# A change to a kernel

A Trainium2 kernel in raw Bass. Each change is traced through the code before it is run; then its result is given, and at the end why.

## The inputs

From the reference program:

~~~python
kernel_name = 'mk_gnn_resnorm_d2_gnn_r32_5546b2'
~~~

The reference program's inputs, by name, type and shape:

~~~text
x: float32 [3125, 128]
src: int32 [53125]
dst: int32 [53125]
edge_type_8: int32 [53125]
L0_gnn_W_w: float32 [8, 128, 128]
L0_gnn_W_al: float32 [8, 128, 128]
L0_gnn_W_ar: float32 [8, 128, 128]
L0_gnn_W_res: float32 [128, 128]
L0_gnn_b_res: float32 [128]
L1_gnn_W1: float32 [128, 128]
L1_gnn_b1: float32 [128]
L1_gnn_g1: float32 [128]
L1_gnn_be1: float32 [128]
L1_gnn_W2: float32 [128, 128]
L1_gnn_b2: float32 [128]
L1_gnn_g2: float32 [128]
L1_gnn_be2: float32 [128]
L1_gnn_W3: float32 [128, 128]
L1_gnn_b3: float32 [128]
~~~

## The kernel

This version passes the check below. Parts that the changes do not touch are left out, as marked.

~~~python
import concourse.bass as bass
from concourse import mybir
from contextlib import ExitStack, contextmanager
import numpy as np
F32 = mybir.dt.float32
F16 = mybir.dt.float16
I32 = mybir.dt.int32
ALU = mybir.AluOpType
ACT = mybir.ActivationFunctionType
AX = mybir.AxisListType
P = 128
N = 3125
F = 128
# ... lines 14 to 16 left out
NB = (N + P - 1) // P
LAST = N - (NB - 1) * P
NPAD = NB * P
# ... lines 20 to 25 left out
CH = 448
NCH = 7
DW = NCH * CH
# ... lines 29 to 33 left out
GW = 16
GB = P // GW
NG = DW // GW
GH = NG // 2
# ... lines 38 to 50 left out
OHS = 6
AHS = 4
S1 = 17
S2 = 21
# ... lines 55 to 74 left out
def window_masks():
    gb = (np.arange(ER) * EW * N) // (E * GW) - 3
    g = np.arange(NG + 1)
    m = np.zeros((ER, NTHR + 1, NG + 1), np.float16)
# ... lines 79 to 82 left out
class Chain:
    def __init__(self, eng, sem):
        self.eng, self.sem, self.n, self.at = eng, sem, 0, 0
# ... lines 86 to 90 left out
    def rounds(self, first, last, per):
        n0 = self.n
        with self.eng.Fori(first, last) as i:
# ... lines 94 to 97 left out
        self.at = 0
def build(nc, x, src, dst, etype, W_w, W_res, b_res, W1, b1, g1, be1, W2, b2, g2, be2, W3, b3, const, masks, out):
    ctx = ExitStack()
    with ctx:
        def sb(name, shape, dt):
            return ctx.enter_context(nc.sbuf_tensor(name, shape, dt))
        def sem(name):
            return ctx.enter_context(nc.semaphore(name))
        table = nc.dram_tensor("node_table", (NPAD, T * 2 * F), F16, kind="Internal").ap()
# ... lines 107 to 112 stand in the diff
        ident16 = sb("ident16", [P, P], F16)
        ones = sb("ones", [P, P], F32)
        eps = sb("eps", [P, 1], F32)
        iota16 = sb("iota16", [P, KW], F16)
        Wc = sb("Wc", [P, 3, F], F32)
        cols = sb("cols", [P, 7], F32)
        scl = sb("scl", [P, 16], F32)
        row_col = sb("row_col", [P, TB * NB], I32)
        rel_col = sb("rel_col", [P, KT], F32)
        lo_col = sb("lo_col", [P, GT, NG], F16)
        key_col = sb("key_col", [P, GT, NG], F16)
        disC = sb("disC", [P, NB], F32)
# ... lines 125 to 130 left out
        mv = sb("mv", [P, 4, 2], F32)
        sd = sb("sd", [P, 8], F32)
        gs = sb("gs", [P, 2], F32)
        mx = sb("mx", [P, 8], F32)
        Yhl = sb("Yhl", [P, NB, 2 * P], F16)
        U = sb("U", [P, 8 * F], F32)
        def u(a, n=1):
            return U[:, a * F:(a + n) * F]
        w1t, w2t, w3t, w4t, xs1, rs1, ob1, hb1 = (u(a) for a in range(8))
        R = sb("R", [P, 6400], F32)
        S = R[:, 0:NPAD]
        disB = R[:, NPAD:2 * NPAD]
# ... lines 143 to 148 left out
        A = sb("A", [P, NB, DW], F16)
        Aflat = A[:, :, :].rearrange("p s d -> p (s d)")
        taken = [0]
        def early(n, dt=F32, parts=P):
            a = taken[0]
            taken[0] += n
            assert taken[0] * 2 <= NB * DW
# ... lines 156 to 162 left out
        mask16 = early((NTHR + 1) * (NG + 1) // 2)[0:ER].bitcast(F16)
# ... lines 164 to 190 left out
        iota = early(DW)
        onehot_ = early(2 * DW)
# ... lines 193 to 198 left out
        acc = ctx.enter_context(nc.psum_tensor("acc", [P, NCH, 512], F32))
        pst = ctx.enter_context(nc.psum_tensor("pst", [P, 4, P], F32))
# ... lines 201 to 232 left out
        s_pass = sem("s_pass")
        block = ctx.enter_context(nc.Block())
        def blk(c):
            return bass.ds(c * P, P)
        def over_blocks(eng, body):
            with eng.Fori(0, ROUNDS) as i:
# ... lines 239 to 245 left out
        def chunk(c):
            return bass.ds(c * CH, CH)
# ... lines 248 to 273 left out
        gS = early(NPAD)
        gB = early(NPAD)
# ... lines 276 to 282 left out
        def agg_pool(pool, q):
            name, k = stages[q]
            rows = table_rows if name == "l0" else y_dram
            with pool.Fori(0, k // 2) as i:
                for b in range(2):
                    pool.wait_ge(g_isl, base_g[q] + i * 2 + b + 1)
                    pool.wait_ge(g_mm, base_mm[q] + i * 2 + b + 1)
                    pool.sem_inc(s_pass, 1)
                    pool.indirect_dma_start(out=(gath16 if name == "l0" else gath)[:, b, :], out_offset=None, in_=rows[:, :],
                                            in_offset=bass.IndirectOffsetOnAxis(ap=islot[:, b:b + 1], axis=0)
                                            ).then_inc(g_ga[b], 16)
        def agg_dve(dve, q):
            name, k = stages[q]
            def tiles(i):
                for b in range(2):
                    if name != "deg":
# ... lines 299 to 301 left out
                        nc.vector.tensor_copy(islot[:, b:b + 1], col[:, bass.ds(i * 2 + b, 1)]).then_inc(g_isl, 1)
                    dve.wait_ge(g_mm, base_mm[q] + i * 2 + b + 1)
                    nc.vector.tensor_scalar((onehot16 if name == "l0" else onehot)[:, b, :], iota, dst_col[:, bass.ds(i * 2 + b, 1)], None,
                                            ALU.is_equal).then_inc(g_oh, 1)
            tiles(0)
            with dve.Fori(1, k // 2) as i:
                tiles(i)
        def agg_pe(pe, q):
            name, k = stages[q]
            if q:
                pe.wait_ge(g_drain, NCH * q)
            for c in range(NCH):
                m = nc.tensor.matmul(acc[:, c, 0:CH], zero, iota[:, 0:CH], start=True, stop=False,
                                     skip_group_check=True)
                if c >= NCH - 2:
                    m.then_inc(g_mm, 1)
            with pe.Fori(0, k // 2) as i:
                for b in range(2):
# ... lines 320 to 324 left out
                    else:
                        parts, hot = [ones[:] if name == "deg" else gath[:, b, :]], onehot
                    for lhs in parts:
                        for c in range(NCH):
                            m = nc.tensor.matmul(acc[:, c, 0:CH], lhs, hot[:, b, c * CH:(c + 1) * CH],
# ... lines 330 to 333 left out
        def general_sp(sp):
            for b in range(RING):
                sp.sem_inc(g_st[b], 16)
            def residual(first, l0):
                def body(c, i, b):
                    sp.wait_ge(g_used, first + c + 1)
                    rows = LAST if isinstance(c, int) else P
                    if l0:
                        sp.dma_start(xs[0:rows, b, :], x[bass.ds(c * P, rows), :]).then_inc(g_res[b], 16)
# ... lines 343 to 346 left out
            def result(stage, dram):
                def body(c, i, b):
                    sp.wait_ge(g_blk, NB * stage + c + 1)
                    rows = LAST if dram is out and isinstance(c, int) else P
                    sp.dma_start(dram[bass.ds(c * P, rows), :], ob[0:rows, b, :]).then_inc(g_st[b], 16)
# ... lines 352 to 367 left out
        def general_pool(pool):
# ... lines 369 to 373 left out
            nc.gpsimd.iota(iota, pattern=[[1, DW]], base=0, channel_multiplier=0,
# ... lines 375 to 380 left out
        def general_act(act):
            act.wait_ge(g_const, 1)
            agg_done(act, 0)
            for c in range(NCH):
                nc.scalar.activation(gB[:, chunk(c)], acc[:, c, 0:CH], ACT.Sqrt).then_inc(g_drain, 1)
            def copy_block(stage, func, bias=None, scale=None):
                def body(c, i, b):
                    act.wait_ge(g_tr, NB * stage + c + 1)
                    act.sem_inc(s_pass, 1)
                    kw = {} if bias is None else dict(bias=bias, scale=scale)
                    nc.scalar.activation(hb[:, b, :], gS[:, blk(c)], func, **kw).then_inc(g_hb, 1)
                return body
            def dis_block(c, i, b):
                act.wait_ge(g_tr, c + 1)
                act.sem_inc(s_pass, 1)
                nc.scalar.copy(hb[:, b, :], gB[:, blk(c)]).then_inc(g_hb, 1)
# ... lines 397 to 400 left out
            for c in range(NCH):
                nc.scalar.activation(gS[:, chunk(c)], acc[:, c, 0:CH], ACT.Copy, scale=scl[:, 8:9]).then_inc(g_drain, 1)
            act.wait_ge(g_drain, 2 * NCH)
            first = copy_block(1, ACT.Copy)
            def l0_block(c, i, b):
# ... lines 406 to 409 left out
                nc.scalar.activation(sd[:, 0:1], mv[:, 0, 1:2], ACT.Sqrt, bias=eps[:], scale=1.0).then_inc(g_var, 1)
                act.wait_ge(g_tr2, c + 1)
                act.sem_inc(s_pass, 1)
                nc.scalar.copy(gS[:, blk(c)], pst[:, 2 + b % 2, :]).then_inc(g_back, 1)
# ... lines 414 to 417 left out
            for j in range(4):
                if j == 0:
                    body = copy_block(2 + j, ACT.Copy)
# ... lines 421 to 427 left out
                if j < 2:
                    for c in range(NCH):
                        act.wait_ge(g_drain, NCH * (2 + j) + c + 1)
                        nc.scalar.activation(gS[:, chunk(c)], gS[:, chunk(c)], ACT.Identity,
                                             bias=cols[:, 3 * j:3 * j + 1], scale=1.0).then_inc(g_bias, 1)
                    act.wait_ge(g_var, nvar + 1)
                    nc.scalar.activation(sd[:, 0:1], mv[:, 0, 1:2], ACT.Sqrt, bias=eps[:], scale=1.0).then_inc(g_var, 1)
                    nvar += 2
                else:
                    act.wait_ge(g_drain, NCH * (3 + j))
            first = copy_block(6, ACT.Identity, cols[:, 6:7], 1.0)
            def fin_block(c, i, b):
                first(c, i, b)
                act.wait_ge(g_var, nvar + c * 2 + 1)
                nc.scalar.activation(sd[:, 0:1], mv[:, 0, 1:2], ACT.Sqrt, bias=eps[:], scale=1.0).then_inc(g_var, 1)
            act.wait_ge(g_tr, RING + NB * 6)
            over_blocks(act, fin_block)
        def general_dve(dve):
            vq = Chain(dve, g_vq)
            dve.sem_inc(g_used, RING)
            dve.sem_inc(g_blk2, 1)
# ... lines 449 to 455 left out
            dve.wait_ge(g_drain, NCH)
            nc.vector.reciprocal(gB, gB).then_inc(g_dis, 1)
            def dis_block(c, i, b):
                dve.wait_ge(g_tr, RING + c + 1)
                nc.vector.tensor_copy(disC[:, bass.ds(c, 1)], pst[:, b % 2, 0:1]).then_inc(g_blk2, 1)
            over_blocks(dve, dis_block)
            agg_dve(dve, 1)
            def norm(c, nv):
                vq.step(nc.vector.bn_stats(bst[:, 0, :], w3t))
                dve.sem_inc(s_pass, 1)
                nc.vector.bn_aggr(mv[:, 0, :], bst[:, 0, :]).then_inc(g_var, 1)
                dve.wait_ge(g_var, nv + c * 2 + 2)
                vq.step(nc.vector.reciprocal(sd[:, 1:2], sd[:, 0:1]))
            def write_out(c, b, stored, nblk):
                dve.wait_ge(g_st[b], stored)
                nc.vector.tensor_scalar(ob[:, b, :], w3t, mv[:, 0, 0:1], sd[:, 1:2], ALU.subtract,
                                        ALU.mult).then_inc(g_blk, 1)
                dve.wait_ge(g_blk, nblk + c + 1)
            def l0_block(c, i, b):
                dve.wait_ge(g_tr, RING + NB + c + 1)
                dve.wait_ge(g_res[b], 32 * i + 32)
                vq.step(nc.vector.tensor_tensor(w4t, pst[:, b % 2, :], rs[:, b, :], ALU.add))
                nc.vector.tensor_scalar(w1t, w4t, 0.0, None, ALU.min).then_inc(g_exp, 1)
                vq.step(nc.vector.scalar_tensor_tensor(w3t, w4t, 0.0, xs[:, b, :], ALU.max, ALU.add))
                dve.sem_inc(g_used, 1)
# ... lines 481 to 489 left out
            for j in range(4):
                def y_block(c, i, b):
                    dve.wait_ge(g_tr, RING + NB * (2 + j) + c + 1)
                    dve.wait_ge(g_st[b], 16 * ((j + 1) * rounds_of(b) + i) + 16)
                    nc.vector.tensor_scalar(ob[:, b, :], pst[:, b % 2, :], disC[:, bass.ds(c, 1)], None,
                                            ALU.mult).then_inc(g_blk, 1)
# ... lines 496 to 498 left out
                for c in range(NCH):
                    nc.vector.tensor_tensor(gS[:, chunk(c)], acc[:, c, 0:CH], gB[:, chunk(c)],
                                            ALU.mult).then_inc(g_drain, 1)
                if j < 2:
                    for c in range(NCH):
                        dve.wait_ge(g_bias, NCH * j + c + 1)
                        w = min(N, (c + 1) * CH) - c * CH
                        v = nc.vector.bn_stats(bst[:, c, :], gS[:, c * CH:c * CH + w])
                    vq.step(v)
                    nc.vector.bn_aggr(mv[:, 0, :], bst[:, 0:NCH, :].rearrange("p c s -> p (c s)")).then_inc(g_var, 1)
# ... lines 509 to 511 left out
            def fin_block(c, i, b):
                dve.wait_ge(g_tr, RING + NB * 6 + c + 1)
                dve.wait_ge(g_res[b], 32 * rounds_of(b) + 16 * i + 16)
                vq.step(nc.vector.tensor_tensor(w3t, pst[:, b % 2, :], xs[:, b, :], ALU.add))
                dve.sem_inc(g_used, 1)
# ... lines 517 to 522 left out
        def general_pe(pe):
            for j in range(2):
                for b in range(EB):
                    m = nc.tensor.transpose(acc[:, j, b * ER:(b + 1) * ER], e_f[0:ER, j, b * P:(b + 1) * P],
                                            ident[0:ER, 0:ER])
# ... lines 528 to 531 left out
            pe.sem_inc(g_tr, RING)
            def dis_block(c, i, b):
                pe.wait_ge(g_hb, c + 1)
                pe.wait_ge(g_blk2, c + 1)
                nc.tensor.transpose(pst[:, b % 2, :], hb[:, b, :], ident[:]).then_inc(g_tr, 1)
# ... lines 537 to 539 left out
            def l0_block(c, i, b):
                pe.wait_ge(g_hb, NB + c + 1)
                nc.tensor.transpose(pst[:, b % 2, :], hb[:, b, :], ident[:]).then_inc(g_tr, 1)
                pe.wait_ge(g_blk, c + 1)
                nc.tensor.transpose(pst[:, 2 + b % 2, :], ob[:, b, :], ident[:]).then_inc(g_tr2, 1)
            over_blocks(pe, l0_block)
            pe.wait_ge(g_back, NB)
            for j in range(4):
                def y_block(c, i, b):
                    pe.wait_ge(g_hb, NB * (2 + j) + c + 1)
                    pe.wait_ge(g_blk, NB * (j + 1) + c)
                    nc.tensor.matmul(pst[:, b % 2, :], hb[:, b, :], Wc[:, min(j, 2), :], start=True,
# ... lines 552 to 554 left out
            def fin_block(c, i, b):
                pe.wait_ge(g_hb, NB * 6 + c + 1)
                pe.wait_ge(g_blk, NB * 5 + c)
                nc.tensor.transpose(pst[:, b % 2, :], hb[:, b, :], ident[:]).then_inc(g_tr, 1)
            over_blocks(pe, fin_block)
        def batch_norm(vq, j):
            vq.step(nc.vector.reciprocal(sd[:, 1:2], sd[:, 0:1]))
            vq.step(nc.vector.tensor_tensor(gs[:, 0:1], sd[:, 1:2], cols[:, 3 * j + 1:3 * j + 2], ALU.mult))
            vq.step(nc.vector.tensor_tensor(sd[:, 1:2], mv[:, 0, 0:1], gs[:, 0:1], ALU.mult))
            return nc.vector.tensor_tensor(gs[:, 1:2], cols[:, 3 * j + 2:3 * j + 3], sd[:, 1:2], ALU.subtract)
        def power_scale(vq, rows, at, n, times=None):
            b = small[:, 12:12 + n]
            vq.step(nc.vector.reduce_max(b, rows, axis=AX.X))
            if times is not None:
                vq.step(nc.vector.tensor_scalar(b, b, times, None, ALU.mult))
            vq.step(nc.vector.tensor_scalar(b, b, 1e-30, None, ALU.max))
            vq.step(nc.vector.tensor_scalar(b.bitcast(I32), b.bitcast(I32), 0x7F800000, None, ALU.bitwise_and))
            vq.step(nc.vector.tensor_scalar(scl[:, 8 + at:8 + at + n], b, 2.0 ** -14, None, ALU.mult))
# ... lines 573 to 581 left out
        k_av = sem("k_av")
        k_acc = sem("k_acc")
        k_ldm = sem("k_ldm")
        k_used = sem("k_used")
        k_z = sem("k_z")
        k_ex = sem("k_ex")
        k_var = sem("k_var")
        k_sq = sem("k_sq")
        k_ob = sem("k_ob")
        k_x1s = sem("k_x1s")
        k_tx = sem("k_tx")
        k_hbx = sem("k_hbx")
# ... lines 594 to 599 stand in the diff
        k_jf = sem("k_jf")
        k_dcc = sem("k_dcc")
        k_ch = sem("k_ch")
        k_se = sem("k_se")
        k_bv = sem("k_bv")
        k_bs = sem("k_bs")
        k_bn = sem("k_bn")
        k_mx = sem("k_mx")
        k_x1l = sem("k_x1l")
# ... lines 609 to 611 left out
        k_fs = sem("k_fs")
        k_fm = sem("k_fm")
        k_fo = sem("k_fo")
        k_out = [sem(f"k_out{b}") for b in range(2)]
        islot_q = sb("islot_q", [P, TB], I32)
        HALF = MARGIN
        L0B = 7 - 1
        NGR = (NB + 3) // 4
        NJ = 1 + (NB - 1) // 4
# ... lines 621 to 626 stand in the diff
        wabs = sb("wabs", [P, F], F32)
        wf = Aflat[:, DW:DW + 4 * 512].bitcast(F32).rearrange("p (a w) -> p a w", a=2)
        of = Aflat[:, 2 * DW:2 * DW + 4 * 512].bitcast(F32).rearrange("p (a w) -> p a w", a=2)
        mvf = sb("mvf", [P, 2, 4, 2], F32)
        sdf = sb("sdf", [P, 2, 4], F32)
        def batches(last):
            return BATCH[:2] if last else BATCH
        def tiles_of(last, q):
            a, e = batches(last)[q]
            return a, min(e, KT - TB * (NB - 1)) if last else e
        def over_rounds(eng, body):
            body(0, True, False)
            with eng.Fori(1, NB - 1) as j:
# ... lines 640 to 643 left out
        def bank(b):
            return b if isinstance(b, int) else bass.ds(b, 1)
        def quick_pool(pool):
            pool.wait_ge(s_idx, 1)
            def gathers(j, first, last):
                for q in range(len(batches(last))):
# ... lines 650 to 652 left out
                    pool.sem_inc(s_pass, 1)
                    a, e = tiles_of(last, q)
                    for i in range(a, e):
                        pool.indirect_dma_start(out=ghl[:, i, 0:2 * F], out_offset=None, in_=table_rows[:, :],
                                                in_offset=bass.IndirectOffsetOnAxis(ap=islot_q[:, i:i + 1], axis=0)
                                                ).then_inc(k_ld[q], 16)
            over_rounds(pool, gathers)
        def quick_sp(sp):
            sp.sem_inc(k_x1s, 16)
            for b in range(TR):
                sp.wait_ge(s_tw[b], table_stored(b))
            def load(m):
                sp.wait_ge(k_used, m + 1)
                rows = LAST if isinstance(m, int) and m == NB - 1 else P
                sp.dma_start(xs1[0:rows], x[bass.ds(m * P, rows), :]).then_inc(k_ldm, 16)
                sp.dma_start(rs1, res_dram[blk(m), :]).then_inc(k_ldm, 16)
            def store(m):
                sp.wait_ge(k_ob, m + 1)
                sp.dma_start(x1_dram[blk(m), :], ob1).then_inc(k_x1s, 16)
            load(0)
            with sp.Fori(0, NB - 2) as m:
                load(m + 1)
                store(m)
# ... lines 676 to 681 stand in the diff
            sp.dma_start(x1b, x1_dram[S1 * P:NPAD, :].rearrange("(c p) f -> p c f", p=P)).then_inc(k_x1l, 16)
            for g in range(NGR):
                sp.wait_ge(k_fo, g + 1)
                if g < NGR - 1:
                    sp.dma_start(out[g * 512:(g + 1) * 512, :].rearrange("(c p) f -> p c f", p=P),
                                 of[:, g % 2, :].rearrange("p (c f) -> p c f", f=F)).then_inc(k_out[g % 2], 16)
                else:
                    sp.dma_start(out[g * 512:N, :], of[0:LAST, g % 2, 0:F]).then_inc(k_out[g % 2], 16)
            for b in range(2):
                sp.wait_ge(k_out[b], 16 * ((NGR + 1 - b) // 2))
        def quick_act(act):
            act.wait_ge(s_idx, 1)
            for a, e in BATCH:
                nc.scalar.copy(islot_q[:, a:e], row_col[:, a:e]).then_inc(k_ix, 1)
# ... lines 696 to 701 left out
            def finish_roots(m):
                act.wait_ge(k_var, m + 1)
                nc.scalar.activation(sd[:, 0:1], mv[:, 0, 1:2], ACT.Sqrt, bias=eps[:], scale=1.0)
                nc.scalar.activation(sd[:, 1:2], small[:, 20:21], ACT.Sqrt).then_inc(k_sq, 1)
            def finish_turn(m):
                act.wait_ge(k_tx, m + 1)
                nc.scalar.copy(hb1, acc[:, 4, 0:F]).then_inc(k_hbx, 1)
            def finish_y(m):
                act.wait_ge(k_y, m + 1)
                act.sem_inc(s_pass, 1)
                nc.scalar.activation(Yhl[:, bass.ds(m, 1), 0:F], acc[:, 5:6, 0:F], ACT.Copy,
                                     scale=dcc[:, bass.ds(m, 1)]).then_inc(k_yh, 1)
            def work(j, first, last):
                n = len(batches(last))
                for q in range(n):
                    if last and q == 1:
                        finish_exp(j - 1)
                    for gi in (2 * q, 2 * q + 1):
                        act.wait_ge(k_pg, GB * j + gi + 1)
                        act.sem_inc(s_pass, 1)
                        nc.scalar.activation(A[:, :, bass.ds(j * P + GW * gi, GW)],
                                             acc[:, 2 + gi % 2, 0:KW].rearrange("p (s r) -> p s r", r=GW),
                                             ACT.Copy).then_inc(k_av, 1)
                    if not last:
                        a, e = BATCH[q]
                        act.wait_ge(k_ld[q], 16 * (e - a) * (j + 1))
                        act.sem_inc(s_pass, 1)
                        nc.scalar.copy(islot_q[:, a:e], row_col[:, bass.ds(TB * j + TB + a, e - a)]).then_inc(k_ix, 1)
                    if not first and not last and q == 1:
                        finish_exp(j - 1)
                    if not first and q == min(2, n - 1):
                        finish_roots(j - 1)
                if not first:
                    finish_turn(j - 1)
                    finish_y(j - 1)
            over_rounds(act, work)
            finish_exp(NB - 1)
# ... lines 739 to 750 stand in the diff
                                                 scale=dcc[:, bass.ds(n, 1)])
# ... lines 752 to 778 stand in the diff
            def roots(g):
                w = min(4, NB - 4 * g)
                act.wait_ge(k_fv, g + 1)
                nc.scalar.activation(sdf[:, g % 2, 0:w], mvf[:, g % 2, 0:w, 1], ACT.Sqrt, bias=eps[:],
                                     scale=1.0).then_inc(k_fs, 1)
            def outputs(g):
                w = min(4, NB - 4 * g)
                act.wait_ge(k_fm, g + 1)
                if g >= 2:
                    act.wait_ge(k_out[g % 2], 16 * (g // 2))
                for k in range(w):
# ... lines 790 to 810 stand in the diff
            dve.sem_inc(k_yl, 1)
            nc.vector.tensor_copy(ident16[:], ident[:])
            nc.vector.memset(ghl[:, :, 2 * F:2 * F + 1], 1.0).then_inc(k_start, 1)
            dve.wait_ge(s_gc, 1)
            def finish_z(m, bk):
                dve.wait_ge(k_acc, m + 1)
                dve.wait_ge(k_ldm, 32 * m + 32)
                stt(w4t, acc[:, bank(bk), 0:F], scl[:, 8:9], rs1, ALU.mult, ALU.add)
# ... lines 819 to 821 left out
            def finish_stats(m):
# ... lines 823 to 825 left out
                dve.sem_inc(s_pass, 1)
                nc.vector.bn_aggr(mv[:, 0, :], bst[:, 0, :]).then_inc(k_var, 1)
            def finish_x1(m):
                dve.wait_ge(k_sq, m + 1)
                vq.step(nc.vector.reciprocal(sd[:, 2:4], sd[:, 0:2]))
                if isinstance(m, int) and m == NB - 1:
                    vq.step(nc.vector.tensor_tensor(sd[:, 3:4], sd[:, 3:4], valid[:], ALU.mult))
                nc.vector.tensor_scalar(disC[:, bass.ds(m, 1)], sd[:, 3:4], 1.0, None, ALU.mult).then_inc(k_used, 1)
                nc.vector.tensor_scalar(dcc[:, bass.ds(m, 1)], sd[:, 3:4], scl[:, 1:2], None, ALU.mult)
                dve.wait_ge(k_x1s, 16 * m + 16)
                nc.vector.tensor_scalar(ob1, w3t, mv[:, 0, 0:1], sd[:, 2:3], ALU.subtract, ALU.mult).then_inc(k_ob, 1)
            def finish_low(m):
                dve.wait_ge(k_yh, m + 1)
                stt(Yhl[:, bass.ds(m, 1), F:2 * F].rearrange("p a f -> p (a f)"), acc[:, 5, 0:F],
                    dcc[:, bass.ds(m, 1)], Yhl[:, bass.ds(m, 1), 0:F].rearrange("p a f -> p (a f)"), ALU.mult,
                    ALU.subtract).then_inc(k_yl, 1)
            def work(j, first, last):
                n = len(batches(last))
                for q in range(n):
                    if last and q == 1:
                        finish_z(j - 1, bank_of(j + 1))
                    for t in range(6 * q, 6 * q + 6):
# ... lines 848 to 850 left out
                        nc.vector.tensor_scalar(aoh[:, t % AHS, 0:P], iota16[:, 0:P],
                                                lo_col[:, t % GT, bass.ds(g, 1)], None, ALU.is_equal)
                        nc.vector.tensor_scalar(aoh[:, t % AHS, P:P + KW], iota16[:],
                                                key_col[:, t % GT, bass.ds(g, 1)], None,
# ... lines 855 to 864 left out
                    for i in range(a, e):
# ... lines 866 to 871 left out
                        nc.vector.tensor_scalar(oh[:, i % OHS, 0:w], iota16[:, 0:w],
                                                rel_col[:, bass.ds(TB * j + i, 1)], None,
                                                ALU.is_equal).then_inc(k_oh, 1)
            work(0, True, False)
            work(1, False, False)
            with vq.rounds(2, NB - 1, 5) as j:
                work(j, False, False)
            work(NB - 1, False, True)
            finish_low(NB - 2)
            finish_z(NB - 1, bank_of(NB - 1))
            finish_stats(NB - 1)
            finish_x1(NB - 1)
# ... lines 884 to 902 stand in the diff
                                                        ALU.max))
                        vq.step(magnitude(wabs[:], Wc[:, 2, :]))
                        nc.vector.tensor_scalar(wabs[:], wabs[:], small[:, 16:17], 1.01, ALU.mult,
                                                ALU.mult).then_inc(k_mx, 1)
                        dve.wait_ge(k_mx, 2)
                        power_scale(vq, pst[:, 3:4, :], 4, 1)
                    nc.vector.tensor_scalar(dcc[:], disC[:], scl[:, q + 1:q + 2], None, ALU.mult).then_inc(k_dcc, 1)
                    def low(g, blocks):
                        dve.wait_ge(k_jh, NJ * (q - 1) + g + 1)
                        for k, n in enumerate(blocks):
                            v = stt(Yhl[:, bass.ds(n, 1), F:2 * F].rearrange("p a f -> p (a f)"), pst[:, k, :],
                                    dcc[:, bass.ds(n, 1)], Yhl[:, bass.ds(n, 1), 0:F].rearrange("p a f -> p (a f)"),
                                    ALU.mult, ALU.subtract)
                        v.then_inc(k_jf, 1)
                    low(0, [0])
                    with dve.Fori(1, NJ) as g:
                        low(g, [4 * g - 3 + k for k in range(4)])
                def stats(c):
                    w = min(N, (c + 1) * CH) - c * CH
                    dve.wait_ge(k_se, NCH * q + c + 1)
                    if q < 2:
                        return nc.vector.bn_stats(bst[:, c, :], S[:, c * CH:c * CH + w])
                    return nc.vector.reduce_max(mx[:, c:c + 1], S[:, c * CH:c * CH + w], axis=AX.X)
                def evacuate(c):
                    dve.wait_ge(k_ch, NCH * q + c + 1)
# ... lines 928 to 934 stand in the diff
                        if c:
                            stats(c - 1)
                    vq.step(stats(NCH - 1))
                if q < 2:
                    nc.vector.bn_aggr(mv[:, 0, :], bst[:, 0:NCH, :].rearrange("p c s -> p (c s)")).then_inc(k_bv, 1)
                    dve.wait_ge(k_bs, q + 1)
                    b = cols[:, 3 * q:3 * q + 1]
                    nc.vector.tensor_tensor(mv[:, 0, 0:1], mv[:, 0, 0:1], b, ALU.add)
                    vq.step(nc.vector.reciprocal(sd[:, 1:2], sd[:, 0:1]))
                    nc.vector.tensor_tensor(mv[:, 0, 0:1], b, mv[:, 0, 0:1], ALU.subtract)
                    vq.step(nc.vector.tensor_tensor(gs[:, 0:1], sd[:, 1:2], cols[:, 3 * q + 1:3 * q + 2], ALU.mult))
                    stt(gs[:, 1:2], mv[:, 0, 0:1], gs[:, 0:1], cols[:, 3 * q + 2:3 * q + 3], ALU.mult,
                        ALU.add).then_inc(k_bn, 1)
            def scales(g):
# ... lines 949 to 951 left out
                stt(nshift[:, g % 2, 0:w], mvf[:, g % 2, 0:w, 0], -1.0, sdf[:, g % 2, 0:w], ALU.mult,
                    ALU.mult).then_inc(k_fm, 1)
            def rows(g):
# ... lines 955 to 958 left out
                ps = pst if g % 2 else acc[:, 0, :].rearrange("p (c f) -> p c f", f=F)
# ... lines 960 to 973 left out
            for c in range(NCH):
# ... lines 975 to 979 left out
            for g in range(NCH - 2, NGR):
                rows(g)
            scales(NGR - 1)
        def quick_pe(pe):
            pe.wait_ge(k_start, 1)
            def finish_turn(m):
                pe.wait_ge(k_ob, m + 1)
                nc.tensor.transpose(acc[:, 4, 0:F], ob1, ident[:]).then_inc(k_tx, 1)
            def finish_y(m):
                pe.wait_ge(k_hbx, m + 1)
                pe.wait_ge(k_yl, m + 1)
                nc.tensor.matmul(acc[:, 5, 0:F], hb1, Wc[:, 0, :], start=True, stop=True).then_inc(k_y, 1)
            def work(j, first, last):
                for q in range(len(batches(last))):
                    for gi in (2 * q, 2 * q + 1):
                        if not (first and gi < 2):
                            pe.wait_ge(k_av, GB * j + gi - 1)
# ... lines 997 to 1001 left out
                        nc.tensor.matmul(acc[:, 2 + gi % 2, bass.ds(j * GW, GW)], ident16[:],
# ... lines 1003 to 1008 left out
                    for i in range(a, e):
# ... lines 1010 to 1016 left out
                        for n, (b, bk) in enumerate(halves):
# ... lines 1018 to 1022 left out
                            lhs = oh[:, i % OHS, own * P:(own + 1) * P]
                            nc.tensor.matmul(acc[:, bank(bk), 0:F + 1], lhs, ghl[:, i, F:2 * F + 1], start=begins,
                                             stop=False)
                            v = nc.tensor.matmul(acc[:, bank(bk), 0:F], lhs, ghl[:, i, 0:F], start=False, stop=ends)
                            if ends:
                                v.then_inc(k_acc, 1)
                                if last and i == e - 1:
                                    pe.sem_inc(k_pt, 1)
                            if n == len(halves) - 1 and not ends:
                                v.then_inc(k_pt, 1)
# ... lines 1033 to 1039 stand in the diff
                if q == 3:
                    pe.wait_ge(k_mx, 1)
                    nc.tensor.matmul(pst[:, 3, :], ones[:], wabs[:], start=True, stop=True).then_inc(k_mx, 1)
                if q:
# ... lines 1044 to 1058 stand in the diff
                                lhs = Yhl[:, bass.ds(s, 1), half * F:(half + 1) * F].rearrange("p a f -> p (a f)")
# ... lines 1060 to 1072 stand in the diff
                    out_, cols_ = (acc[:, c:c + 1, 0:CH], slice(c * CH, (c + 1) * CH)) if isinstance(c, int) else \
                        (acc[:, bass.ds(c, 1), 0:CH], bass.ds(c * CH, CH))
                    for s in blocks:
                        for half in range(2):
                            v = nc.tensor.matmul(out_, Yhl[:, s, half * F:(half + 1) * F], A[:, s, cols_],
                                                 start=False, stop=(s == NB - 1 and half == 1))
# ... lines 1079 to 1085 stand in the diff
                w = min(4, NB - 4 * g)
                pe.wait_ge(k_fa, g + 1)
                if g >= 2:
                    pe.wait_ge(k_fv, g - 1)
                ps = pst if g % 2 else acc[:, 0, :].rearrange("p (c f) -> p c f", f=F)
                for k in range(w):
# ... lines 1092 to 1101 stand in the diff
                if c >= 2:
                    turn_rows(c - 2)
            for g in range(NCH - 2, NGR):
                turn_rows(g)
        def load_x(eng, c, b):
            rows = LAST if isinstance(c, int) and c == NB - 1 else P
            eng.dma_start(xs[0:rows, b, :], x[bass.ds(c * P, rows), :]).then_inc(s_xin[b], 16)
        @block.sync
        def _(sp):
            for b in range(TR):
                sp.sem_inc(s_tw[b], 32)
            half = NB // 2
            load_x(sp, 0, 0)
            sp.dma_start(x_all[:, 0:half, :], x[0:half * P, :].rearrange("(c p) f -> p c f", p=P)).then_inc(s_xa[0], 16)
# ... lines 1116 to 1130 left out
            def stores(first, last):
                with sp.Fori(first, last) as i:
# ... lines 1133 to 1148 left out
        def _(pool):
# ... lines 1150 to 1154 left out
            nc.gpsimd.memset(ident[:], 0.0).then_inc(s_const, 1)
            pool.wait_ge(s_const, 2)
            nc.gpsimd.affine_select(out=ident[:], in_=ident[:], compare_op=ALU.not_equal, fill=1.0, base=0,
                                    pattern=[[-1, P]], channel_multiplier=1).then_inc(s_const, 1)
            nc.gpsimd.memset(ones[:], 1.0)
            nc.gpsimd.memset(eps[:], EPS)
# ... lines 1161 to 1171 left out
            for j, w in enumerate((W1, W2, W3)):
                pool.dma_start(Wc[:, j, :], w).then_inc(s_w1, 16)
# ... lines 1174 to 1177 left out
            for h in range(2):
                for m in range(GROWS):
                    at = h * GE + m * GR
                    pool.indirect_dma_start(out=g_e[0:GH, at:at + GR], out_offset=None, in_=packed[:, :],
                                            in_offset=bass.IndirectOffsetOnAxis(ap=g_idx[0:GH, h, m:m + 1], axis=0)
# ... lines 1183 to 1191 left out
        def _(act):
# ... lines 1193 to 1195 left out
            half = NB // 2
            act.wait_ge(s_const, 1)
            act.dma_start(x_all[:, half:NB - 1, :],
                          x[half * P:(NB - 1) * P, :].rearrange("(c p) f -> p c f", p=P)).then_inc(s_xa[1], 16)
# ... lines 1200 to 1203 left out
            nc.scalar.copy(sd[:, 7:8], eps[:])
            def turned(c, b):
                act.wait_ge(s_xt, c + 1)
                nc.scalar.copy(hb[:, b, :], pst[:, b, :]).then_inc(s_xTs, 1)
            def high(c, i, b):
                act.wait_ge(s_mm1, c + 1)
                act.wait_ge(s_tw[b], 32 * i + 32)
                nc.scalar.copy(rrow[:, b, :], acc[:, 6, 0:F])
                nc.scalar.activation(trow[:, b, :, 0:F],
                                     acc[:, 2 * b:2 * b + 2, :].rearrange("p a (u f) -> p (a u) f", f=F), ACT.Copy,
                                     scale=scl[:, 0:1]).then_inc(s_thi, 1)
# ... lines 1215 to 1220 left out
            high(0, 0, 0)
            turn_and_load(2, 2)
            high(1, 0, 1)
            turn_and_load(3, 0)
            high(2, 0, 2)
            with act.Fori(1, TROUNDS - 2) as i:
                for b in range(TR):
                    turn_and_load(i * TR + b + 1, (b + 1) % TR)
                    high(i * TR + b, i, b)
            for c in range(NB - 1 - 2 * TR, NB - 1):
                (turn_and_load if c + 1 + TR < NB else turned)(c + 1, (c + 1) % TR)
                high(c, c // TR, c % TR)
            high(NB - 1, TROUNDS, 0)
            act.wait_ge(s_et, 1)
            for j, col in enumerate((row_col, rel_col)):
                v = nc.scalar.copy(col[:, 0:KT].rearrange("q (p b) -> q b p", b=EB),
# ... lines 1237 to 1239 left out
            for h in range(2):
                for col, bank in ((key_col, 4 + h), (lo_col, h)):
                    v = nc.scalar.copy(col[:, :, h * GH:(h + 1) * GH],
# ... lines 1243 to 1254 left out
        def _(dve):
# ... lines 1256 to 1265 left out
            half = NB // 2
            dve.wait_ge(s_xa[0], 16)
            nc.vector.tensor_reduce(small[:, 3:4], x_all[:, 0:half, :].rearrange("p c f -> p (c f)"), AX.X, ALU.max,
                                    apply_absolute_value=True)
            dve.wait_ge(s_xa[1], 32)
            vq.step(nc.vector.tensor_reduce(small[:, 4:5], x_all[:, half:NB, :].rearrange("p c f -> p (c f)"), AX.X,
# ... lines 1272 to 1283 left out
            dve.sem_inc(s_scl, 1)
# ... lines 1285 to 1287 left out
            def low(c, b):
                dve.wait_ge(s_thi, c + 1)
                stt(trow[:, b, :, F:2 * F], acc[:, 2 * b:2 * b + 2, :].rearrange("p a (u f) -> p (a u) f", f=F),
                    scl[:, 0:1], trow[:, b, :, 0:F], ALU.mult, ALU.subtract).then_inc(s_tlo, 1)
# ... lines 1292 to 1311 left out
            vq.step(stt(e_pack[0:ER], t_src[0:ER], float(GW * KCODE - P), n, ALU.mult, ALU.add))
            vq.step(stt(e_pack[0:ER], d, float(KCODE), e_pack[0:ER], ALU.mult, ALU.add))
            low(6, 0)
            stt(e_pack[0:ER], t_dst[0:ER], float(GCODE - GW * KCODE), e_pack[0:ER], ALU.mult,
# ... lines 1316 to 1326 left out
            stt(ef[:, 2, :], n, float(T), e_int[0:ER, 2, :], ALU.mult, ALU.add).then_inc(s_ef, 1)
            stt(small[0:GH, 0:2], off_i[0:GH, 0:2], -float(GR), off_i[0:GH, 2:4], ALU.mult, ALU.add)
            with dve.Fori(3, TROUNDS - 3) as i:
# ... lines 1330 to 1351 left out
            magnitude(wtmp[:], Wc[:, :, :].rearrange("p j f -> p (j f)"))
# ... lines 1353 to 1356 left out
            vq.step(stt(small[:, 10:12], small[:, 6:8], 1.01 * N ** 0.5, small[:, 8:10], ALU.mult, ALU.add))
            nc.vector.tensor_scalar(wtmp[:, 0:F], wtmp[:, 0:F], 1.01 * F ** 0.5, None, ALU.mult)
            for j in range(2):
                w = wtmp[:, (1 + j) * F:(2 + j) * F]
                v = nc.vector.tensor_scalar(w, w, small[:, 10 + j:11 + j], None, ALU.mult)
# ... lines 1362 to 1366 left out
            for h in range(2):
                half_ = slice(h * GE, (h + 1) * GE)
# ... lines 1369 to 1379 left out
            power_scale(vq, pst[:, 0:3, :], 1, 3)
# ... lines 1381 to 1386 left out
        def _(pe):
            pe.wait_ge(s_const, 3)
            def turn(c, count, b):
# ... lines 1390 to 1392 left out
                nc.tensor.transpose(pst[:, b, :], xs[:, b, :], ident[:]).then_inc(s_xt, 1)
            def products(c, b):
# ... lines 1395 to 1403 left out
                nc.tensor.matmul(acc[:, 6, 0:F], ones[0:1, :], bres[0:1, :], start=False, stop=True).then_inc(s_mm1, 1)
# ... lines 1405 to 1412 left out
            nc.tensor.matmul(acc[:, 5, 0:1 + F], ones[:], bounds[:], start=True, stop=True).then_inc(s_bnp, 1)
# ... lines 1414 to 1426 left out
            for j in range(4):
                h, nxt = j % 2, j // 2
                for m in range(NTHR + 1):
                    a = m * (NG + 1) + h * GH + nxt
# ... lines 1431 to 1436 left out
            with pe.Fori(3, TROUNDS) as i:
# ... lines 1438 to 1443 left out
            for j in range(2):
                for b in range(EB):
                    v = nc.tensor.transpose(acc[:, 2 + j, b * ER:(b + 1) * ER], e_f[0:ER, 2 + j, b * P:(b + 1) * P],
                                            ident[0:ER, 0:ER])
# ... lines 1448 to 1450 left out
            nc.tensor.matmul(acc[:, 6, 4:5], ones[:], small[:, 2:3], start=True, stop=True).then_inc(s_vsum, 1)
            pe.wait_ge(s_bnd, 2)
            nc.tensor.matmul(pst[:, 0:3, :].rearrange("p q f -> p (q f)"), ones[:], wtmp[:], start=True,
# ... lines 1454 to 1456 left out
            for src_, bank in ((g_a, 4), (g_b, 0)):
                for h in range(2):
                    for e in range(GT):
                        v = nc.tensor.transpose(acc[:, bank + h, e * GH:(e + 1) * GH],
                                                src_[0:GH, h * GE + e * P:h * GE + (e + 1) * P], ident[0:GH, 0:GH])
# ... lines 1462 to 1471 left out
def kernel(**inputs):
# ... lines 1473 to 1478 left out
    for name in _INS:
        a = _np.ascontiguousarray(inputs[name])
        arrays[f"in_{name}_dram"] = a
        args.append(nc.dram_tensor(f"in_{name}_dram", a.shape, _mybir.dt.from_np(a.dtype), kind="ExternalInput").ap())
    c = constants()
    arrays["const_dram"] = c
    args.append(nc.dram_tensor("const_dram", c.shape, _mybir.dt.float32, kind="ExternalInput").ap())
    m = window_masks()
    arrays["masks_dram"] = m
    args.append(nc.dram_tensor("masks_dram", m.shape, _mybir.dt.float16, kind="ExternalInput").ap())
    args.append(nc.dram_tensor("out_0_dram", (N, F), _mybir.dt.float32, kind="ExternalOutput").ap())
# ... lines 1490 to 1492 left out
~~~

## The check

Each version is built for the chip and then run in the instruction-level simulator with its race detector on. The run must end, and the outputs must be finite and agree with the reference within bounds. A version can fail by a data race, a semaphore race, a deadlock, NaN or inf, wrong values, a read of memory that it has not written, or a refusal by the build. The simulator fills memory that was never written with NaN and refuses most reads of bytes that still belong to an earlier tile.

## Change 1, to the kernel above

~~~diff
--- before.py
+++ after.py
@@ -107,6 +107,7 @@
         table_rows = table.rearrange("n (t f) -> (n t) f", f=2 * F)
         res_dram = nc.dram_tensor("residual_rows", (NPAD, F), F32, kind="Internal").ap()
         y_dram = nc.dram_tensor("y_rows", (NPAD, F), F32, kind="Internal").ap()
+        dis_dram = nc.dram_tensor("degree_roots", (NB, P), F32, kind="Internal").ap()
         x1_dram = nc.dram_tensor("x1_rows", (NPAD, F), F32, kind="Internal").ap()
         packed = nc.dram_tensor("packed_edges", (CROWS, GR), I32, kind="Internal").ap()
         ident = sb("ident", [P, P], F32)
@@ -594,6 +595,10 @@
         k_y = sem("k_y")
         k_yh = sem("k_yh")
         k_yl = sem("k_yl")
+        k_dt = sem("k_dt")
+        k_dr = sem("k_dr")
+        k_ds = sem("k_ds")
+        k_db = sem("k_db")
         k_js = sem("k_js")
         k_jd = sem("k_jd")
         k_jh = sem("k_jh")
@@ -621,6 +626,7 @@
         first_in = U[:, 512:512 + F]
         def group_in(k):
             return U[:, k * F:(k + 1) * F]
+        dis_rows = U[0:NB, F:2 * F]
         nshift = sb("nshift", [P, 2, 4], F32)
         x1a = Yhl[:, 0:S1, :].rearrange("p c f -> p (c f)").bitcast(F32).rearrange("p (c f) -> p c f", f=F)
         x1b = Aflat[:, 0:(NB - S1) * 2 * F].bitcast(F32).rearrange("p (c f) -> p c f", f=F)
@@ -676,6 +682,10 @@
             load(NB - 1)
             store(NB - 2)
             store(NB - 1)
+            sp.wait_ge(k_dr, 1)
+            sp.dma_start(dis_dram, dis_rows).then_inc(k_ds, 16)
+            sp.wait_ge(k_ds, 16)
+            sp.dma_start(disB, bass.AP(tensor=dis_dram.tensor, offset=0, ap=[[0, P], [1, NPAD]])).then_inc(k_db, 16)
             sp.wait_ge(k_ch, NCH * 3 + 1)
             sp.wait_ge(k_x1s, 16 * NB + 16)
             sp.dma_start(x1a, x1_dram[0:S1 * P, :].rearrange("(c p) f -> p c f", p=P)).then_inc(k_x1l, 16)
@@ -739,12 +749,16 @@
             finish_roots(NB - 1)
             finish_turn(NB - 1)
             finish_y(NB - 1)
-            for q in range(4):
+            act.wait_ge(k_dt, 1)
+            nc.scalar.copy(dis_rows, pst[0:NB, 0, :]).then_inc(k_dr, 1)
+            act.wait_ge(k_bv, 1)
+            nc.scalar.activation(sd[:, 0:1], mv[:, 0, 1:2], ACT.Sqrt, bias=eps[:], scale=1.0).then_inc(k_bs, 1)
+            for q in range(1, 4):
                 def apply(g, cols_in, operand):
                     bias, scale = (gs[:, 1:2], gs[:, 0:1]) if q < 3 else (cols[:, 6:7], 1.0)
                     nc.scalar.activation(operand, S[:, cols_in], ACT.Relu, bias=bias, scale=scale).then_inc(k_js, 1)
                 def high(g, blocks):
-                    act.wait_ge(k_jd, NJ * q + g + 1)
+                    act.wait_ge(k_jd, NJ * (q - 1) + g + 1)
                     act.sem_inc(s_pass, 1)
                     for k, n in enumerate(blocks):
                         v = nc.scalar.activation(Yhl[:, bass.ds(n, 1), 0:F], pst[:, k:k + 1, :], ACT.Copy,
@@ -752,27 +766,18 @@
                     v.then_inc(k_jh, 1)
                 def four(g):
                     return [4 * g - 3 + k for k in range(4)]
-                if q == 0:
-                    act.wait_ge(k_jd, 1)
-                    nc.scalar.copy(disB[:, 0:F], pst[:, 0, :]).then_inc(k_jf, 1)
-                    with act.Fori(1, NJ) as g:
-                        act.wait_ge(k_jd, g + 1)
-                        act.sem_inc(s_pass, 1)
-                        nc.scalar.activation(disB[:, bass.ds((4 * g - 3) * F, 512)],
-                                             pst[:, :, :].rearrange("p k f -> p (k f)"), ACT.Copy).then_inc(k_jf, 1)
+                if q < 3:
+                    act.wait_ge(k_bn, q)
                 else:
-                    if q < 3:
-                        act.wait_ge(k_bn, q)
-                    else:
-                        act.wait_ge(k_se, NCH * q)
-                    apply(0, slice(0, F), first_in)
-                    apply(1, slice(F, F + 512), U[:, 0:512])
-                    act.wait_ge(k_dcc, q)
-                    high(0, [0])
-                    with act.Fori(1, NJ - 1) as g:
-                        high(g, four(g))
-                        apply(g + 1, bass.ds((4 * g + 1) * F, 512), U[:, 0:512])
-                    high(NJ - 1, four(NJ - 1))
+                    act.wait_ge(k_se, NCH * q)
+                apply(0, slice(0, F), first_in)
+                apply(1, slice(F, F + 512), U[:, 0:512])
+                act.wait_ge(k_dcc, q)
+                high(0, [0])
+                with act.Fori(1, NJ - 1) as g:
+                    high(g, four(g))
+                    apply(g + 1, bass.ds((4 * g + 1) * F, 512), U[:, 0:512])
+                high(NJ - 1, four(NJ - 1))
                 if q < 2:
                     act.wait_ge(k_bv, q + 1)
                     nc.scalar.activation(sd[:, 0:1], mv[:, 0, 1:2], ACT.Sqrt, bias=eps[:], scale=1.0).then_inc(k_bs, 1)
@@ -790,21 +795,23 @@
                     v = nc.scalar.activation(of[:, g % 2, k * F:(k + 1) * F], wf[:, g % 2, k * F:(k + 1) * F],
                                              ACT.Identity, bias=nshift[:, g % 2, k:k + 1], scale=sdf[:, g % 2, k:k + 1])
                 v.then_inc(k_fo, 1)
-            act.wait_ge(k_jd, NJ * 4)
-            act.wait_ge(k_x1s, 16 * NB + 16)
-            for g in range(NGR):
+            def with_bias(g):
                 w = min(512, NPAD - 512 * g)
                 act.wait_ge(k_se, NCH * 3 + min(NCH, (512 * g + w + CH - 1) // CH))
                 if g >= 2:
                     act.wait_ge(k_ft, g - 1)
                 nc.scalar.activation(U[:, (g % 2) * 512:(g % 2) * 512 + w], S[:, 512 * g:512 * g + w], ACT.Identity,
                                      bias=cols[:, 6:7], scale=1.0).then_inc(k_fa, 1)
+            act.wait_ge(k_jd, NJ * 3)
+            act.wait_ge(k_x1s, 16 * NB + 16)
+            with_bias(0)
+            with_bias(1)
+            for g in range(NGR):
+                roots(g)
+                if g + 2 < NGR:
+                    with_bias(g + 2)
                 if g:
-                    roots(g - 1)
-                if g >= 2:
-                    outputs(g - 2)
-            roots(NGR - 1)
-            outputs(NGR - 2)
+                    outputs(g - 1)
             outputs(NGR - 1)
         def quick_dve(dve, vq):
             dve.sem_inc(k_used, 1)
@@ -884,19 +891,7 @@
             finish_low(NB - 1)
             vq.step(nc.vector.memset(S[:, DW:], 0.0))
             for q in range(4):
-                if q == 0:
-                    def diagonal(operand, n):
-                        return nc.vector.tensor_scalar(operand, ident[:], disC[:, bass.ds(n, 1)], None, ALU.mult)
-                    diagonal(first_in, 0).then_inc(k_js, 1)
-                    for k in range(4):
-                        v = diagonal(group_in(k), 1 + k)
-                    v.then_inc(k_js, 1)
-                    with dve.Fori(1, NJ - 1) as g:
-                        dve.wait_ge(k_jd, g + 1)
-                        for k in range(4):
-                            v = diagonal(group_in(k), 4 * g + 1 + k)
-                        v.then_inc(k_js, 1)
-                else:
+                if q:
                     if q == 3:
                         vq.step(nc.vector.reduce_max(small[:, 16:17], mx[:, 0:NCH], axis=AX.X))
                         vq.step(nc.vector.tensor_scalar(small[:, 16:17], small[:, 16:17], cols[:, 6:7], 0.0, ALU.add,
@@ -928,7 +923,7 @@
                     stt(S[:, chunk(c)], acc[:, c, 0:CH], scl[:, 9 + q:10 + q], disB[:, chunk(c)], ALU.mult,
                         ALU.mult).then_inc(k_se, 1)
                 if q == 0:
-                    dve.wait_ge(k_jf, NJ)
+                    dve.wait_ge(k_db, 16)
                 if q < 3:
                     for c in range(NCH):
                         evacuate(c)
@@ -1033,7 +1028,17 @@
                         if q == (1 if last else 3) and i == a + 1 and not first:
                             finish_y(j - 1)
             over_rounds(pe, work)
+            def begin_last_chunk(blocks):
+                for s in blocks:
+                    for half in range(2):
+                        nc.tensor.matmul(acc[:, NCH - 1, 0:CH], Yhl[:, s, half * F:(half + 1) * F],
+                                         A[:, s, (NCH - 1) * CH:DW], start=(s == 0 and half == 0), stop=False)
+            pe.wait_ge(k_av, NG)
+            pe.wait_ge(k_yl, NB - 1)
+            begin_last_chunk(range(0, 12))
             finish_turn(NB - 1)
+            nc.tensor.transpose(pst[0:NB, 0, :], disC[:], ident[:]).then_inc(k_dt, 1)
+            begin_last_chunk(range(12, S2))
             finish_y(NB - 1)
             pe.wait_ge(k_yl, NB + 1)
             for q in range(4):
@@ -1044,15 +1049,14 @@
                     pe.wait_ge(k_se, NCH * q)
                     pe.wait_ge(k_dcc, q)
                 def job(g, operands):
-                    pe.wait_ge(k_js, NJ * q + g + 1)
+                    pe.wait_ge(k_js, NJ * (q - 1) + g + 1)
                     for k, operand in enumerate(operands):
-                        lhs, rhs = (ones[:], operand) if q == 0 else (operand, Wc[:, min(q, 2), :])
-                        v = nc.tensor.matmul(pst[:, k, :], lhs, rhs, start=True, stop=True)
+                        v = nc.tensor.matmul(pst[:, k, :], operand, Wc[:, min(q, 2), :], start=True, stop=True)
                     v.then_inc(k_jd, 1)
                 four = [group_in(k) for k in range(4)]
                 def add(s):
                     for half in range(2):
-                        for c in range(NCH):
+                        for c in range(NCH - (q == 0)):
                             if isinstance(s, int):
                                 lhs, rhs = Yhl[:, s, half * F:(half + 1) * F], A[:, s, c * CH:(c + 1) * CH]
                             else:
@@ -1060,13 +1064,15 @@
                                 rhs = A[:, bass.ds(s, 1), c * CH:(c + 1) * CH].rearrange("p a f -> p (a f)")
                             nc.tensor.matmul(acc[:, c, 0:CH], lhs, rhs, start=(isinstance(s, int) and half == 0),
                                              stop=False)
-                job(0, [first_in])
-                pe.wait_ge(k_jf, NJ * q + 1)
-                job(1, four)
+                if q:
+                    job(0, [first_in])
+                    pe.wait_ge(k_jf, NJ * (q - 1) + 1)
+                    job(1, four)
                 add(0)
                 with pe.Fori(0, NJ - 2 - (q == 3)) as i:
-                    pe.wait_ge(k_jf, NJ * q + i + 2)
-                    job(i + 2, four)
+                    if q:
+                        pe.wait_ge(k_jf, NJ * (q - 1) + i + 2)
+                        job(i + 2, four)
                     for k in range(4):
                         add(i * 4 + 1 + k)
                 def finish_chunk(c, blocks, last=True):
@@ -1079,7 +1085,8 @@
                     if last:
                         v.then_inc(k_ch, 1)
                 if q < 3:
-                    pe.wait_ge(k_jf, NJ * q + NJ)
+                    if q:
+                        pe.wait_ge(k_jf, NJ * q)
                     with pe.Fori(0, NCH) as c:
                         finish_chunk(c, range(S2, NB))
             def turn_rows(g):
@@ -1092,10 +1099,10 @@
                     v = nc.tensor.transpose(ps[:, k, :], U[:, (g % 2) * 512 + k * F:(g % 2) * 512 + (k + 1) * F],
                                             ident[:])
                 v.then_inc(k_ft, 1)
-            pe.wait_ge(k_jf, NJ * 3 + NJ - 1)
+            pe.wait_ge(k_jf, NJ * 3 - 1)
             job(NJ - 1, four)
             finish_chunk(0, range(S1, S2), last=False)
-            pe.wait_ge(k_jf, NJ * 4)
+            pe.wait_ge(k_jf, NJ * 3)
             finish_chunk(0, range(S2, NB))
             for c in range(1, NCH):
                 finish_chunk(c, range(S1, NB))
~~~

### Trace

1. Hunks in order.
- a. New DRAM tensor `dis_dram` [25,128] fp32.
- b. New semaphores `k_dt`, `k_dr`, `k_ds`, `k_db`.
- c. `dis_rows = U[0:25, 128:256]`, the bytes of `w2t` and `group_in(1)`.
- d. SP: waits `k_dr`, stores `dis_rows` to `dis_dram`, waits `k_ds`, broadcast-loads `disB`, increments `k_db`.
- e. ACT: copies `pst[0:25,0,:]` to `dis_rows`; the q=0 Sqrt is hoisted; loop is q=1..3; the `k_jd` base becomes `NJ*(q-1)`.
- f. ACT: q=0 copies into `disB` removed, with their `k_jd` waits and `k_jf` increments.
- g. ACT tail: `with_bias`, `roots`, `outputs` reordered; `k_jd` target `NJ*3`.
- h. DVE: `diagonal` block removed (`k_js` increments, `k_jd` waits).
- i. DVE q=0 waits `k_db` 16 instead of `k_jf` NJ.
- j. PE: `begin_last_chunk` into `acc` bank 6; transpose `disC` to `pst[0:25,0,:]`.
- k–n. PE: no jobs at q=0; `add` skips c=6 at q=0; `k_js`/`k_jf` rebased.

2. Constants: NB=25, NPAD=3200, NJ=1+24//4=7, NGR=7, NG=3136/16=196, GB=8, S2=21. PSUM: `acc` banks 0–6; `pst` 4×128×4 B = 2 KiB, one bank.

3. Counts. `k_js`: 7 `apply` per q (0, 1, loop g+1=2..6), q=1..3, total 21; the job wait `NJ*(q-1)+g+1` gives 1..7, 8..14, 15..21. After the loop `job(NJ-1, four)` has q=3 and waits 21. `k_jd`: for q=1,2 jobs 0, 1, then i=0..4 gives 2..6; q=3 gives 2..5 plus the tail job; total 21 = `NJ*3`. `k_jf` now comes only from `low`: 7 per q. q=1: waits 1, then i+2=2..6, then 7. q=3: 15, 16..19, tail 20, then 21. `k_jh` wait `NJ*(q-1)+g+1` is unchanged and q=0 never raised it. All match.

4. `k_bs`/`k_bv`: hoisted Sqrt waits `k_bv` 1, gives `k_bs` 1; in the loop `if q < 2` fires for q=1 only, giving 2. DVE waits q+1 for q=0,1. Balanced.

5. Accumulation at q=0. Bank 6 gets s=0..11, then 12..20, first matmul with `start`. `add` covers s=0 and i=0..4 → s=1..20 on banks 0..5. `finish_chunk(c, range(21,25))` runs for all 7 banks. Each bank sums 0..24 once. Between the two halves only bank 4 and `pst` are written, so no flag clearing touches bank 6.

6. Inputs of `begin_last_chunk`. `A[:, s, 2688:3136]`: `k_av` total is 24×8+4=196=NG (last round has 2 batches, 4 groups), so all `A` writes are complete. `Yhl[0..20]`: `k_yl` starts at 1, `finish_low(m)` makes it m+2, so 24 means blocks 0..22 are done in both halves (`finish_low` waits `k_yh`). Can 24 arrive without later PE work? `finish_y(23)` in the last round already waits `k_yl` 24, and `finish_low(22)` waits for `finish_y(22)` through `k_yh`. No cycle. Is bank 6 free? Earlier printed users are the prologue's `acc[:, 6, ...]`; `bank_of` is left out.

7. `add(0)` at q=0 now starts right after `pe.wait_ge(k_yl, NB+1)`. That is `finish_low(24)`, the last reader of bank 5; it follows `k_yh` 25 (ACT's bank 5 and bank 4 reads) and, on DVE, `finish_z(24)`, whose read was fenced by the later chain to `k_ob`. Banks 2,3 are covered by `k_av` 196. Safe.

8. Transpose of `disC`. Operand [128,25] fp32 in SBUF, output [25,128] fp32 in PSUM, `ident` [128,128]: legal. `pst` readers before it are in the prologue. Is the write of `disC[:,24]` ordered before it? `finish_x1(24)` on DVE issues:
 - `tensor_scalar(disC[:, ds(m,1)], ...).then_inc(k_used, 1)`
 - `tensor_scalar(dcc...)`, no increment
 - `dve.wait_ge(k_x1s, ...)`
 - `tensor_scalar(ob1, ...).then_inc(k_ob, 1)`
 PE's `finish_turn(24)` waits `k_ob` 25 and not `k_used`. The Trainium skill, "PSUM — Partial Sum Buffer", states that the VectorE queue is strict FIFO and that an increment attached to an engine instruction fires on its completion. The `ob1` instruction is two datapath instructions later than the `disC` write. The order holds through `k_ob`. The same shape carries `dcc[:,m]`: written without an increment, read by ACT after `k_y`, which descends from `k_ob`. All 25 columns are written: m=0..23 in the rounds, 24 after.

9. ACT copy into `dis_rows`. Waits `k_dt` 1, so `pst` is written and PE does not touch `pst` again until `job(0)` at q=1, which waits `k_js` 1 from ACT's `apply`, later than the copy, and `k_dcc`. Destination is `w2t`. Its quick-path users sit in left-out lines (`finish_exp`, `finish_stats`); block 24's uses precede `bn_aggr` → `k_var` 25 → `finish_roots` → `k_sq` → `k_ob` 25 → transpose → `k_dt`. Ordered. `ob1` (columns 768–896), being stored, is disjoint.

10. Next write over `dis_rows`: `apply(1, ..., U[:, 0:512])` at q=1, after `k_bn` 1. DVE raises `k_bn` after waiting `k_db` 16; that DMA was issued after `k_ds` 16, the completion of the read of `dis_rows`. Closed by `dve.wait_ge(k_db, 16)`.

11. `disB` load. Source AP `[[0,128],[1,3200]]` over 25×128=3200 elements, in bounds, element n = `disC[n%128, n//128]`, equal to what the ones×diagonal product gave. A source may repeat. Row 12,800 B. Each DMA has its own semaphore. `disB` is `R[:,3200:6400]`; other aliases of `R` are left out. The write comes after `k_dr`, hence after `k_ob` 25, PE's main loop and ACT's `finish_y(24)`; only `finish_low(24)` and `memset(S[:, DW:])` (columns 3136–3200) may overlap it, both disjoint.

12. Deadlock at q=0: ACT copy → SP → `k_db`; PE `finish_y(24)` needs `k_hbx` 25, from ACT before its `k_dt` wait, and the `k_dt` transpose comes before that PE wait. SP's `store(24)` needs only `k_ob`. No cycle.

13. ACT tail. Order: bias0, bias1, roots0, bias2, roots1, bias3, out0, roots2, bias4, out1, roots3, bias5, out2, roots4, bias6, out3, roots5, out4, roots6, out5, out6.
 - `with_bias(g+2)` waits `k_ft` g+1, turn g done: frees the U half. Turn g needs `k_fa` g+1 and `k_fv` g−1, both earlier.
 - `roots(g)` writes `sdf[g%2]`, last read by `outputs(g-2)`, issued earlier on ACT with instructions between; DVE's `scales(g-2)` was waited by `k_fm`. roots6 follows out4 directly: a write after read on a FIFO engine, with a `k_fv` wait; the old tail had roots after outputs at wider spacing.
 - Cycle? `roots(0)` now follows bias1, which needs `k_se` 21+ceil(1024/448)=24; `roots(g)` follows bias(g+1), needing min(7, ceil(512(g+2)/448)) chunks: 3,4,5,6,7. The old order had the same pairing: bias(g+1) then roots(g). `outputs(g-1)` now follows bias(g+2) rather than bias(g+1): out0 needs chunk count ceil(2048/448)=5, out1 6, out2 7. DVE interleaves `evacuate(c)` and `rows` in left-out lines; PE does turn(c−2) after chunk c. If `rows(2)` waits for out0 before reusing `wf[0]`, it must come after evacuate(4). The tail `range(NCH-2, NGR)` leaves rows 0..4 in the c-loop, so `rows(c-2)` pairs with chunk c: rows2 with c=4, rows3 with c=5, rows4 with c=6. With evacuate first, exactly enough. The order within the trip is not printed.
 - Bank 0 reuse by turn 0 waits `k_fa` 1, after `k_se` 23. Unchanged.

14. Weighing. Counts balance, the accumulation is complete, the new DRAM round trip is fenced at each hop. The riskiest new access is the PE transpose reading `disC[:,24]`, closed by `pe.wait_ge(k_ob, m + 1)` in `finish_turn(NB - 1)`. Next come the zero-slack tail order and bank 6, both decided partly in unprinted lines. The printed lines show no fault; a pass is forecast.

Verdict before the run: it passes the check (chance of passing: 73 in 100).

### Result

The version passed the check.

## Why change 1 passed

A near version failed with a data race:

~~~text
PsumBankConflict: PSUM bank conflict (core 0): Activation READ(acc) and the earlier PE WRITE(acc) both use PSUM bank 4, partitions 0-31, and nothing orders them: the earlier instruction is PE instruction #2358 and engine Activation is only synchronized with PE instructions through #2357.
Prior Instruction I-5943 :  PE Matmult out=[dt.float32@acc_set+2176:[[3584, 25], [1, 128]]] in=[dt.float32@ident_set:[[128, 128], [1, 128]], dt.float32@disC_set:[[25, 128], [1, 25]]] start_tensor_calc=True stop_tensor_calc=True is_transpose=True tile_size=(128, 32) tile_position=(0, 0)  update:S[k_dt]++1
[cut]
~~~

From that version to this one:

~~~diff
--- before.py
+++ after.py
@@ -751,5 +751,5 @@
             finish_y(NB - 1)
             act.wait_ge(k_dt, 1)
-            nc.scalar.copy(dis_rows, acc[0:NB, 4, P:2 * P]).then_inc(k_dr, 1)
+            nc.scalar.copy(dis_rows, pst[0:NB, 0, :]).then_inc(k_dr, 1)
             act.wait_ge(k_bv, 1)
             nc.scalar.activation(sd[:, 0:1], mv[:, 0, 1:2], ACT.Sqrt, bias=eps[:], scale=1.0).then_inc(k_bs, 1)
@@ -1038,5 +1038,5 @@
             begin_last_chunk(range(0, 12))
             finish_turn(NB - 1)
-            nc.tensor.transpose(acc[0:NB, 4, P:2 * P], disC[:], ident[:]).then_inc(k_dt, 1)
+            nc.tensor.transpose(pst[0:NB, 0, :], disC[:], ident[:]).then_inc(k_dt, 1)
             begin_last_chunk(range(12, S2))
             finish_y(NB - 1)
~~~

The riskiest choice is the PSUM bank for the new `disC` transpose. PE issues it directly after `finish_turn(NB - 1)`, whose transpose into `acc[:, 4, 0:F]` raises `k_tx`. That increment releases ACT's `nc.scalar.copy(hb1, acc[:, 4, 0:F])`, and PE does not wait for `k_hbx` until `finish_y(NB - 1)`. The new transpose can therefore run during that copy.

The near version wrote it to `acc[0:NB, 4, P:2 * P]`. The message shows I-5943 at `acc_set+2176` = 4×512+128, on 25 partitions, within 0-31. ACT was synchronized through PE #2357, likely the `k_tx` transpose, and not #2358. The unnamed read is likely the `hb1` copy, because the `dis_rows` copy waits on `k_dt`.

The deciding rule comes from the Trainium skill, "PSUM — Partial Sum Buffer": two engines on one bank × quadrant collide even on disjoint columns. The message agrees with it.

The passing line `nc.tensor.transpose(pst[0:NB, 0, :], disC[:], ident[:])` targets `pst`, 4×128×4 B = 2 KiB, the one bank beside the seven of `acc`. ACT reads it only after `act.wait_ge(k_dt, 1)`. PE's next write there, `job(0, [first_in])` at q=1, waits on `k_js` 1, raised by ACT after the copy. A chip run: not run.

The trace in hindsight. Steps 2, 8 and 9 decided it: `pst` is its own bank, fenced by `k_dt` and `k_js`. Step 14 ranked the `disC` read as riskiest and never named ACT's concurrent bank 4 read.

False steps:
- Step 11, "only `finish_low(24)` and `memset`": PE's q=0 matmuls and `store(NB - 1)` can also overlap; both are disjoint from `disB`.
- Step 13, "with instructions between": `roots(g)` follows `outputs(g-2)` directly for every g=2..6.
- Step 13, "wider spacing": the old tail also put roots6 directly after out4.

Steps 6, 9, 11 and 13 rested on left-out lines. The pass settles bank 6, `w2t`, the `R` aliases and the tail order for the simulator only.

To carry over. When a PE write is inserted right after a matmul or transpose whose semaphore releases another engine's PSUM read, check the bank × quadrant of the new output against that read, not its columns. If they share one, another bank, another quadrant or a wait on the reader's completion cures it.
